# A change to a kernel

A Trainium2 kernel in raw Bass. Each change is traced through the code before it is run; then its result is given, and at the end why.

## The inputs

The reference program's inputs, by name, type and shape:

~~~text
x: float32 [6250, 256]
src: int32 [100000]
dst: int32 [100000]
edge_attr_4: float32 [100000, 4]
edge_attr_8: float32 [100000, 8]
node_vec1: float32 [6250, 1]
L0_gnn_W_gc: float32 [256, 256]
L0_gnn_b_gc: float32 [256]
L0_gnn_W_res: float32 [256, 256]
L0_gnn_b_res: float32 [256]
L0_gnn_Wg: float32 [256, 64]
L0_gnn_bg: float32 [64]
L0_gnn_w1: float32 [64, 256, 512]
L0_gnn_b1: float32 [64, 512]
L0_gnn_w2: float32 [64, 512, 256]
L0_gnn_b2: float32 [64, 256]
L0_gnn_gamma: float32 [256]
L0_gnn_beta: float32 [256]
L1_gnn_w_neigh: float32 [256, 256]
L1_gnn_w_self: float32 [256, 256]
L1_gnn_b_self: float32 [256]
L2_gnn_W_conv: float32 [256, 128]
L2_gnn_b_conv: float32 [128]
L2_gnn_W_lin: float32 [128, 256]
L2_gnn_b_lin: float32 [256]
L3_gnn_sc_w0: float32 [64, 64]
L3_gnn_sc_w1: float32 [64, 64]
L3_gnn_lin1_w0: float32 [64, 64]
L3_gnn_lin1_w1: float32 [64, 64]
L3_gnn_fc_w1: float32 [8, 64]
L3_gnn_fc_w2: float32 [64, 256]
L3_gnn_lin2_w00: float32 [64, 64]
L3_gnn_lin2_w01: float32 [64, 64]
L3_gnn_lin2_w10: float32 [64, 64]
L3_gnn_lin2_w11: float32 [64, 64]
~~~

## The kernel

This version passes the check below. Parts that the changes do not touch are left out, as marked.

~~~python
from contextlib import ExitStack
import numpy as np
import concourse.bass as bass
from concourse import mybir
F32 = mybir.dt.float32
I32 = mybir.dt.int32
U32 = mybir.dt.uint32
BF16 = mybir.dt.bfloat16
ALU = mybir.AluOpType
ACT = mybir.ActivationFunctionType
AX_X = mybir.AxisListType.X
ds = bass.ds
N = 6250
E = 100000
D = 256
P = 125
T = N // P
Q = 128
WIN = 128
WPI = 16
WINDOWS = -(-((E + T * (WIN - 1)) // WIN) // WPI) * WPI
# ... lines 22 to 25 left out
GROUPS_W = 8
WG = WINDOWS // GROUPS_W
EC = E // P
X_EXP = 64
HID = 512
CAP = 1024
MT = -(-((2 * N + X_EXP * (Q - 1)) // Q) // 6) * 6
TOK_ROWS = MT * Q
MUL = 64
# ... lines 35 to 39 left out
class Chain:
    def __init__(self, eng, sem, base=0):
        self.eng, self.sem, self.base, self.n = eng, sem, base, 0
    def __call__(self, ins):
        self.n += 1
        ins.then_inc(self.sem, 1)
        self.eng.wait_ge(self.sem, self.base + self.n)
def for_tiles(eng, count, body, ahead=(), ring=2, turns=False):
    def call(f, t, b, turn):
        f(t, b, turn if turns else is_zero(turn))
    def step(t, b, turn, last_b):
        for lead, f in ahead:
            if last_b is None or last_b + lead < ring:
                call(f, t + lead, (b + lead) % ring, turn + (b + lead) // ring)
        call(body, t, b, turn)
# ... lines 55 to 61 left out
    if count > 2 * ring:
        with eng.Fori(1, count // ring - 1) as i:
            for b in range(ring):
                step(ring * i + b, b, i, None)
    for b in range(ring):
        step(count - ring + b, b, count // ring - 1, b)
def staggered(count, *steps):
    most = max(lead for lead, _ in steps)
    for at in range(-most, count):
        for lead, f in steps:
            if 0 <= at + lead < count:
                f(at + lead)
def load_values(eng, row, most):
    return eng.bass.values_load_multi_w_load_instructions(
        row, engines=[eng.engine], min_val=0, max_val=most,
        skip_runtime_bounds_check_because="the table of windows is clamped to these bounds where it is written")[1]
# ... lines 78 to 83 left out
def bc(ap, axis, shape):
    return ap.unsqueeze(axis).broadcast_to(shape)
class Net:
    def __init__(self, nc, ctx, a):
        self.nc, self.a = nc, a
        def sb(name, shape, dt=F32):
            return ctx.enter_context(nc.sbuf_tensor(name, shape, dt))
        self.x = sb("x_res", [P, T, D])
        self.acc_full = sb("acc", [Q, T * 2 * D])
        self.acc = self.acc_full[0:P, :]
        self.src_w = sb("src_w", [Q, WINDOWS], I32)
        self.dst_w = sb("dst_w", [Q, WINDOWS])
        self.win_tab = sb("win_tab", [1, 2 * WINDOWS], I32)
        self.ident = sb("ident", [Q, Q])
        self.iota_i = sb("iota_i", [Q, MT])
        self.first_edge = sb("first_edge", [WG, GROUPS_W], I32)
        self.base_col = sb("base_col", [WG, GROUPS_W])
        self.below = sb("below", [P, T])
        self.flag = sb("flag", [1, 1], I32)
# ... lines 103 to 105 left out
        self.b2_parts = dram(nc, "b2_parts", [3, X_EXP, D], BF16)
        self.edge_rows = dram(nc, "edge_rows", [EPAD, ROW])
        self.ones = sb("ones", [Q, Q])
        self.tri = sb("tri", [Q, Q])
        self.deg_out = sb("deg_out", [P, T])
        self.deg_in = sb("deg_in", [P, T])
        self.ra = sb("ra", [P, T])
        self.rb = sb("rb", [P, T])
        self.root_out = sb("root_out", [P, T])
        self.root_in = sb("root_in", [P, T])
        self.root_loop = sb("root_loop", [P, T])
        self.mean_in = sb("mean_in", [P, T])
        self.rc = sb("rc", [P, T])
        self.rstd = sb("rstd", [P, T])
        self.nmr = sb("nmr", [P, T])
        self.eps = sb("eps", [Q, 1])
        self.bank = [ctx.enter_context(nc.psum_tensor(f"bank{i}", [Q, 512], F32)) for i in range(8)]
        self.used = []
    def acc_view(self, width):
        return self.acc[:, 0:T * width].rearrange("p (t d) -> p t d", d=width)
    def phase(self, name):
        return Phase(self, name)
class Phase:
    def __init__(self, net, name):
        self.net, self.nc, self.name = net, net.nc, name
        self.ctx = ExitStack()
        if len(net.used) > 120:
            self.nc.clear_and_free_semaphores(net.used)
            self.nc.all_engine_barrier()
            net.used = []
    def __enter__(self):
        return self
    def __exit__(self, *e):
        return self.ctx.__exit__(*e)
    def sb(self, name, shape, dt=F32):
        return self.ctx.enter_context(self.nc.sbuf_tensor(f"{self.name}_{name}", shape, dt))
    def sem(self, name):
        sem = self.nc.alloc_semaphore(f"{self.name}_{name}")
        self.net.used.append(sem)
        return sem
    def block(self):
        return self.nc.Block()
def ceil_div(step, dve, out, x, divisor, whole, over):
    step(dve.tensor_scalar(out, x, 1.0 / divisor, None, ALU.mult))
    step(dve.tensor_copy(whole, out))
    step(dve.tensor_copy(over, whole))
    step(dve.tensor_tensor(out, out, over, ALU.subtract))
    step(dve.tensor_scalar(out, out, 0.0, None, ALU.is_gt))
    step(dve.tensor_tensor(out, out, over, ALU.add))
def split_parts(step, dve, parts, whole):
    for k in range(3):
        step(dve.tensor_copy(parts[k], whole))
        if k < 2:
            step(dve.tensor_tensor(whole, whole, parts[k], ALU.subtract))
def split_node(step, dve, ids, tile, lane, whole, size=P):
    step(dve.tensor_copy(lane, ids))
    step(dve.tensor_scalar(whole, lane, 1.0 / size, None, ALU.mult))
    step(dve.tensor_copy(tile, whole))
    step(dve.scalar_tensor_tensor(lane, tile, -float(size), lane, ALU.mult, ALU.add))
    low = whole.bitcast(F32)
    step(dve.tensor_scalar(low, lane, 0.0, None, ALU.is_lt))
    step(dve.tensor_tensor(tile, tile, low, ALU.subtract))
    step(dve.scalar_tensor_tensor(lane, low, float(size), lane, ALU.mult, ALU.add))
    step(dve.tensor_scalar(low, lane, float(size), None, ALU.is_ge))
    step(dve.tensor_tensor(tile, tile, low, ALU.add))
    step(dve.scalar_tensor_tensor(lane, low, -float(size), lane, ALU.mult, ALU.add))
def prepare(net, outb):
    a = net.a
    COLS = 8
    with net.phase("prep") as ph:
        base = net.acc
        ids = [base[:, k * EC:(k + 1) * EC].bitcast(I32) for k in (0, 1)]
        next_dst = base[:, 2 * EC:3 * EC].bitcast(I32)
        tiles, lanes = base[:, 3 * EC:4 * EC], base[:, 4 * EC:5 * EC]
# ... lines 180 to 203 stand in the diff
        s_const, s_x, s_ids = ph.sem("const"), ph.sem("x"), [ph.sem("src"), ph.sem("dst")]
        s_step, s_hot, s_used, s_hist = ph.sem("step"), ph.sem("hot"), ph.sem("used"), ph.sem("hist")
        s_below, s_cnt, s_pairs, s_end = ph.sem("below"), ph.sem("cnt"), ph.sem("pairs"), ph.sem("end")
# ... lines 207 to 251 stand in the diff
                for to, of, rows in ((net.edges, a["edge_index"], 192), (net.attr, a["edge_attr"], 192)):
                    act.dma_start(to.rearrange("(r n) k -> r (n k)", r=rows),
# ... lines 254 to 304 stand in the diff
                step(dve.tensor_copy(lanes_bf[:, :], lanes))
                with dve.Fori(0, EC // COLS // 2) as g:
# ... lines 307 to 346 stand in the diff
    nc, a = net.nc, net.a
    base = net.acc
    dst = base[:, EC:2 * EC].bitcast(I32)
    tiles, lanes = base[:, 2 * EC:3 * EC], base[:, 3 * EC:4 * EC]
    whole, place = base[:, 4 * EC:5 * EC].bitcast(I32), base[:, 5 * EC:6 * EC]
    scal_rows = dram(nc, "scal_rows", [E, 8])
    of_column = "(p c) k -> p c k"
    sources = (a["edge_index"][0:E].rearrange(of_column, c=EC), a["edge_attr"][0:E].rearrange(of_column, c=EC),
               a["edge_attr_8"].rearrange(of_column, c=EC))
    targets = (net.edges, net.attr, scal_rows)
    with net.phase("group") as ph:
        count, offset, junk = ph.sb("count", [P, T]), ph.sb("offset", [P, T]), ph.sb("junk", [P, T])
        to = [ph.sb(f"to{b}", [P, 1], I32) for b in (0, 1)]
        rec = [(ph.sb(f"ids{b}", [P, 2], I32), ph.sb(f"attr{b}", [P, 4]), ph.sb(f"scal{b}", [P, 8])) for b in (0, 1)]
        rows = [ph.sb(f"rows{b}", [P, 8]) for b in (0, 1)]
        cols = [ph.sb(f"cols{b}", [8, P]) for b in (0, 1)]
        s_step, s_count, s_offset, s_place = ph.sem("step"), ph.sem("count"), ph.sem("offset"), ph.sem("place")
        s_rec, s_to, s_sent = [ph.sem("rec0"), ph.sem("rec1")], ph.sem("to"), [ph.sem("sent0"), ph.sem("sent1")]
        s_idle, s_grouped, s_rows = ph.sem("idle"), ph.sem("grouped"), [ph.sem("rows0"), ph.sem("rows1")]
        s_turned, s_flat, s_stored = ph.sem("turned"), ph.sem("flat"), [ph.sem("stored0"), ph.sem("stored1")]
        def unordered(eng):
            return eng.If(eng.value_load(net.flag[0:1, 0:1], min_val=0, max_val=E) > 0)
        with ph.block() as block:
            @block.vector
            def _(dve):
                with unordered(dve):
                    step = Chain(dve, s_step)
                    split_node(step, dve, dst, tiles, lanes, whole)
                    step(dve.tensor_copy(count[:, 0:1], net.below[:, 0:1]))
                    dve.tensor_tensor(count[:, 1:T], net.below[:, 1:T], net.below[:, 0:T - 1],
                                      ALU.subtract).then_inc(s_count, 1)
                    dve.wait_ge(s_offset, 1)
                    dve.tensor_copy(offset[:, :], net.bank[0][0:P, 0:T]).then_inc(s_place, 1)
                    with dve.Fori(0, EC) as c:
                        dve.wait_ge(s_place, 2 * c + 1)
                        dve.scalar_tensor_tensor(junk[:, :], net.iota_i[0:P, 0:T], tiles[:, ds(c, 1)], offset[:, :],
                                                 ALU.is_equal, ALU.mult,
                                                 accum_out=place[:, ds(c, 1)]).then_inc(s_place, 1)
                        dve.wait_ge(s_place, 2 * c + 2)
                        dve.scalar_tensor_tensor(offset[:, :], net.iota_i[0:P, 0:T], tiles[:, ds(c, 1)], offset[:, :],
                                                 ALU.is_equal, ALU.add).then_inc(s_place, 1)
                    dve.wait_ge(s_place, 2 * EC + 1)
                    def stage(t, b, first):
                        if not first:
                            dve.wait_ge(s_sent[b], (t - b) * 24)
                        dve.tensor_copy(to[b][:, :], place[:, ds(t, 1)]).then_inc(s_to, 1)
                    for_tiles(dve, EC, stage)
                    def copy(t, b, first):
                        dve.wait_ge(s_turned, t + 1)
                        if not first:
                            dve.wait_ge(s_stored[b], (t - b) * 8)
                        dve.tensor_copy(cols[b][:, :], net.bank[b][0:8, 0:P]).then_inc(s_flat, 1)
                    for_tiles(dve, EC, copy)
            @block.tensor
            def _(pe):
                with unordered(pe):
                    pe.wait_ge(s_count, 1)
                    pe.matmul(net.bank[0][0:P, 0:T], net.tri[0:P, 0:P], count[:, :], start=True, stop=False,
                              skip_group_check=True)
                    pe.matmul(net.bank[0][0:P, 1:T], net.ones[0:P, 0:P], net.below[:, 0:T - 1], start=False, stop=True,
                              skip_group_check=True).then_inc(s_offset, 1)
                    def turn(t, b, first):
                        pe.wait_ge(s_rows[b], (t - b) * 8 + 16)
                        if not first:
                            pe.wait_ge(s_flat, t - 1)
                        pe.transpose(net.bank[b][0:8, 0:P], rows[b][:, :], net.ident[0:P, 0:P]).then_inc(s_turned, 1)
                    for_tiles(pe, EC, turn)
            @block.sync
            def _(sp):
                with unordered(sp):
                    def load(t, b, first):
                        if not first:
# ... lines 419 to 421 left out
                    for_tiles(sp, EC, load)
                    def load_rows(t, b, first):
                        if not first:
# ... lines 425 to 427 left out
                    for_tiles(sp, EC, load_rows)
            @block.gpsimd
            def _(pool):
                with unordered(pool):
                    def send(t, b, first):
# ... lines 433 to 435 left out
                        for r, target in zip(rec[b], targets):
                            pool.indirect_dma_start(
                                out=target[:, :], out_offset=bass.IndirectOffsetOnAxis(ap=to[b][:, 0:1], axis=0),
                                in_=r[:, :], in_offset=None, bounds_check=E - 1, oob_is_err=False).then_inc(s_sent[b], 16)
                    for_tiles(pool, EC, send)
                    for b in (0, 1):
                        pool.wait_ge(s_sent[b], 24 * EC)
                    pool.sem_inc(s_grouped, 1)
            @block.scalar
            def _(act):
                with unordered(act):
                    def store(t, b, first):
                        act.wait_ge(s_flat, t + 1)
                        act.dma_start(net.scal_t[:, ds(P * t, P)], cols[b][:, :]).then_inc(s_stored[b], 16)
                    for_tiles(act, EC, store)
                    for b in (0, 1):
                        act.wait_ge(s_stored[b], 8 * EC)
def load_windows(net):
    with net.phase("windows") as ph:
        got = [ph.sb(f"got{g}", [WG, 2 * WIN], I32) for g in range(GROUPS_W)]
        src = [ph.sb(f"src{g}", [WG, WIN]) for g in range(GROUPS_W)]
        dst = [ph.sb(f"dst{g}", [WG, WIN]) for g in range(GROUPS_W)]
        s_got, s_flat, s_turned = ph.sem("got"), ph.sem("flat"), ph.sem("turned")
        of_src, of_dst = net.bank[0:2], net.bank[2:4]
        with ph.block() as block:
            @block.gpsimd
            def _(pool):
                for g in range(GROUPS_W):
                    pool.indirect_dma_start(
                        out=got[g][:, :], out_offset=None, in_=net.edges[:, :],
                        in_offset=bass.IndirectOffsetOnAxis(ap=net.first_edge[:, g:g + 1], axis=0)).then_inc(s_got, 16)
            @block.vector
            def _(dve):
                dve.wait_ge(s_got, 16 * GROUPS_W)
                for g in range(GROUPS_W):
                    dve.tensor_copy(src[g][:, :], got[g][:, 0::2]).then_inc(s_flat, 1)
                    dve.tensor_scalar(dst[g][:, :], got[g][:, 1::2], net.base_col[:, g:g + 1], None,
                                      ALU.subtract).then_inc(s_flat, 1)
                dve.wait_ge(s_turned, 2 * GROUPS_W)
# ... lines 475 to 479 left out
            def _(pe):
                for g in range(GROUPS_W):
                    pe.wait_ge(s_flat, 2 * g + 2)
                    k, c = divmod(g, GROUPS_W // 2)
                    for of, to in ((src[g], of_src[k]), (dst[g], of_dst[k])):
                        pe.transpose(to[:, WG * c:WG * (c + 1)], of[:, :], net.ident[0:WG, 0:WG]).then_inc(s_turned, 1)
def node_row(view, t):
    return view[:, ds(t, 1), :].rearrange("p a d -> p (a d)")
STORE = 5
# ... lines 489 to 491 left out
def aggregate(net, tag, table, degrees=False, root=None, shift=None, batches=(0, 0)):
# ... lines 493 to 498 left out
    BANKS = 4
    with net.phase(tag) as ph:
# ... lines 501 to 505 left out
        s_hot, s_sum, s_add = ph.sem("hot"), ph.sem("sum"), ph.sem("add")
        s_ones, s_const, s_root, s_rooted = ph.sem("ones"), ph.sem("const"), ph.sem("root"), ph.sem("rooted")
# ... lines 508 to 516 left out
        first_batch, count = batches
# ... lines 518 to 531 left out
        with ph.block() as block:
# ... lines 533 to 548 left out
            def _(dve):
                def stage(i, r):
                    if r % PER == 0:
                        dve.wait_ge(s_sum, WPI * i + r + PER)
                        dve.tensor_copy(idx[r // PER][:, :].bitcast(F32),
                                        net.src_w[:, ds(WPI * i + r, PER)].bitcast(F32)).then_inc(s_idx, 1)
                def match(i, r):
                    dve.tensor_scalar(hot[r % HOTS][:, :], net.iota_i[:, 0:HOT_W], net.dst_w[:, ds(WPI * i + r, 1)], None,
                                      ALU.is_equal).then_inc(s_hot, 1)
                def add(i, w, tile):
                    dve.wait_ge(s_sum, WPI * i + w + 1 + WPI)
                    dve.wait_ge(s_add, WPI * i + w + BANKS)
                    row, bank = node_row(acc, tile), net.bank[w % BANKS]
                    if degrees:
                        count = net.deg_in[:, ds(tile, 1)]
                        dve.tensor_tensor(count, count, bank[0:P, D:D + 1], ALU.add)
                    dve.tensor_tensor(row, row, bank[0:P, 0:D], ALU.add).then_inc(s_add, 1)
# ... lines 566 to 595 left out
                if shift:
                    dve.wait_ge(s_ones, 16 * loads)
                    dve.tensor_scalar(shift_cols[:, :], net.ones[:, 0:P], shift_c[:, :], None, ALU.mult).then_inc(s_const, 1)
# ... lines 599 to 601 left out
            def _(pe):
                pe.sem_inc(s_sum, WPI)
# ... lines 604 to 607 left out
                if shift:
                    pe.wait_ge(s_const, 1)
                    pe.matmul(side[0:P, 0:D], shift_cols[:, :], shift_w[:, :], start=True, stop=False)
                    pe.matmul(side[0:P, 0:D], net.ones[0:1, 0:P], shift_b[:, :], start=False, stop=True).then_inc(s_root, 1)
# ... lines 612 to 625 left out
                def body(i, tile, last):
                    for w in range(WPI):
# ... lines 628 to 632 left out
                        pe.wait_ge(s_hot, WPI * i + w + 1)
                        pe.wait_ge(s_add, WPI * i + w + 1)
                        pe.wait_ge(s_msg[w], 16 * i + 16)
                        pe.matmul(net.bank[w % BANKS][0:P, 0:sums], hot[w % HOTS][:, 0:P], msg[w][:, :],
                                  start=True, stop=True).then_inc(s_sum, 1)
# ... lines 638 to 647 left out
            def _(act):
                def hidden(j):
# ... lines 650 to 652 left out
                    act.activation(hid[j % 2][:, :], zb[0:MUL, 0:BATCH * Q], ACT.Silu, scale=8 ** -0.5).then_inc(s_hid, 1)
                def keep(j, c):
# ... lines 655 to 660 left out
                    act.activation(to[:, :, 1, :], of[:, :, 1, :], ACT.Copy).then_inc(s_made, 1)
                def body(i, tile, last):
                    for j in (2 * i, 2 * i + 1):
# ... lines 664 to 667 left out
                        if j % 2 == 0 and root and tile and not to_x:
                            act.wait_ge(s_root, i + 1)
                            act.activation(node_root(net, i), side[0:P, 0:D], ACT.Copy).then_inc(s_rooted, 1)
                iterations(act, body)
            @block.sync
            def _(sp):
# ... lines 674 to 696 left out
                for b in (0, 1):
                    sp.wait_ge(s_kept[b], 16 * (count // 2))
# ... lines 699 to 703 left out
def table_stage(net, tag, table, load, stage, products, scale, make_w=None, by=None, keep=True, clear=None,
                clear_sums=False, init=False, after=None):
    RING = 2 * STORE
    with net.phase(tag) as ph:
# ... lines 708 to 717 left out
        s_stored, s_clear, s_zero = [ph.sem("stored0"), ph.sem("stored1")], ph.sem("clear"), ph.sem("zero")
        loads = load(None, ph, None)
        acc = net.acc_view(D)
        def cols(t):
# ... lines 722 to 728 left out
        with ph.block() as block:
            @block.sync
            def _(sp):
                load(sp, ph, s_w)
                for g in range(T // STORE):
                    sp.wait_ge(s_emitted, STORE * g + STORE)
                    sp.dma_start(tiles_of(table, STORE * g), out[g % 2][:, :, :]).then_inc(s_stored[g % 2], 16)
# ... lines 736 to 738 left out
            def _(pool):
                if clear is not None:
                    pool.memset(clear, 0.0).then_inc(s_clear, 1)
                if clear_sums:
                    pool.memset(nothing[:, :], 0.0).then_inc(s_zero, 1)
                    pool.wait_ge(s_zero, 1)
                    for t in range(T):
                        pool.wait_ge(s_updated, t + 1)
                        pool.tensor_copy(node_row(acc, t), nothing[:, :]).then_inc(s_clear, 1)
# ... lines 748 to 752 left out
            def _(act):
                def root(t):
                    if last_of_group(t):
                        act.wait_ge(s_aggr, t + 1)
                        act.activation(group(net.rstd, t), mv[:, (t - STORE + 1) % RING:t % RING + 1, 1], ACT.Sqrt,
                                       bias=net.eps[0:P, :]).then_inc(s_root, 1)
# ... lines 759 to 764 left out
                def copy(t):
# ... lines 766 to 768 left out
                    act.activation(cols(t), turned[t % 2][:, 0:2 * P], ACT.Copy).then_inc(s_copied, 1)
                def emit(t):
# ... lines 771 to 775 left out
                    act.activation(slot(t), product[t % 2][0:P, 0:D], ACT.Copy,
                                   scale=1.0 if scale is None else scale[:, t:t + 1]).then_inc(s_emitted, 1)
                if make_w:
                    act.wait_ge(s_made, 1)
                    act.activation(net.got["w"][:, :, :].rearrange("p c n -> p (c n)"), made[:, :], ACT.Copy).then_inc(s_w_ready, 1)
                staggered(T, (9, root), (5, relu), (2, copy), (0, emit))
            @block.tensor
            def _(pe):
                def turn(t):
# ... lines 785 to 787 left out
                    for c in (0, 1):
                        mm = pe.transpose(turned[t % 2][:, c * P:(c + 1) * P], rows[t % STORE][:, c * Q:(c + 1) * Q],
                                          net.ident[0:P, 0:P])
                    mm.then_inc(s_turned, 1)
                def body(t):
# ... lines 793 to 797 left out
                    products(pe, cols(t), product[t % 2], beside[t % 2]).then_inc(s_product, 1)
# ... lines 799 to 833 left out
def node_stage(net, tag, chunks, load, stage, products, finish, steps=0, store=None, before=None, rows_to=None):
    with net.phase(tag) as ph:
        rows = [ph.sb(f"rows{b}", [P, chunks * Q]) for b in (0, 1)]
        cols = [ph.sb(f"cols{b}", [Q, chunks, P]) for b in (0, 1)]
# ... lines 838 to 842 left out
        with ph.block() as block:
# ... lines 844 to 869 left out
            def _(pe):
                def turn(t, b, first):
                    pe.wait_ge(s_staged, t + 1)
                    for c in range(chunks):
                        mm = pe.transpose(turned[b][:, c * P:(c + 1) * P], rows[b][:, c * Q:(c + 1) * Q],
                                          net.ident[0:P, 0:P])
                    mm.then_inc(s_turned, 1)
                def body(t, b, first):
# ... lines 878 to 880 left out
                    products(pe, cols[b], product[b]).then_inc(s_product, 1)
# ... lines 882 to 889 left out
                        ins = dve.tensor_scalar(to, of, net.got["bias"][:, :], None, ALU.add)
# ... lines 891 to 920 left out
def row_of(vector, parts=P):
# ... lines 922 to 924 left out
def experts(net, tokens, outb):
    nc, a = net.nc, net.a
    xm = net.acc_view(D)
    with ExitStack() as ctx:
        def sb(name, shape, dt=F32):
            return ctx.enter_context(nc.sbuf_tensor(f"moe_{name}", shape, dt))
# ... lines 931 to 947 left out
        def products(pe, cols, po):
            for c in (0, 1):
                mm = pe.matmul(po[0:P, 0:X_EXP], cols[:, c, :], net.got["wg"][:, c, :], start=(c == 0), stop=(c == 1))
# ... lines 951 to 956 left out
        with net.phase("rank") as ph:
            counts, col, coli = ph.sb("counts", [P, X_EXP]), ph.sb("col", [X_EXP, 8]), ph.sb("coli", [X_EXP, 1], I32)
            past, tiles_bc, start = ph.sb("past", [X_EXP, MT]), ph.sb("tiles_bc", [X_EXP, P]), ph.sb("start", [P, X_EXP])
# ... lines 960 to 963 left out
            before = ph.sb("before", [P, T, X_EXP])
# ... lines 965 to 969 left out
            s_counts, s_cnt, s_tiles, s_end, s_past = (ph.sem("counts"), ph.sem("cnt"), ph.sem("tiles"),
                                                       ph.sem("end"), ph.sem("past"))
            s_rows, s_diff, s_exp, s_zero = ph.sem("rows"), ph.sem("diff"), ph.sem("exp"), ph.sem("zero")
            small, exp_h, start_h = net.bank[2], net.bank[3], net.bank[4]
            MAP = 4
            slot, slot_i = ph.sb("slot", [P, T, 2]), ph.sb("slot_i", [P, T, 2], I32)
            slot_tile, slot_lane, number = ph.sb("slot_tile", [P, T, 2]), ph.sb("slot_lane", [P, T, 2]), ph.sb("number", [P, T, 2])
            lane_hot = [free[:, b * Q:(b + 1) * Q] for b in range(MAP)]
# ... lines 978 to 980 left out
            s_number, s_lane, s_tile, s_map = ph.sem("number"), ph.sem("lane"), ph.sem("tile"), ph.sem("map")
            by_place = net.bank[5]
            with ph.block() as block:
# ... lines 984 to 990 left out
                def _(pe):
                    flat = mask[:, :, :].rearrange("p t e -> p (t e)")
# ... lines 993 to 1004 left out
                    pe.matmul(small[0:X_EXP, 0:1], counts[:, :], net.ones[0:P, 0:1], start=True, stop=True).then_inc(s_cnt, 1)
                    pe.wait_ge(s_tiles, 1)
                    pe.matmul(small[0:X_EXP, 1:2], net.tri[0:X_EXP, 0:X_EXP], col[:, 1:2], start=True, stop=True)
                    pe.matmul(start_h[0:P, 0:X_EXP], tiles_bc[:, :], net.tri[0:X_EXP, 0:X_EXP],
                              start=True, stop=True).then_inc(s_end, 1)
                    pe.wait_ge(s_past, 1)
                    pe.matmul(exp_h[0:1, 0:MT], net.ones[0:X_EXP, 0:1], past[:, :], start=True, stop=True).then_inc(s_rows, 1)
# ... lines 1012 to 1017 left out
                def _(act):
                    for k, of in chunks:
                        act.wait_ge(s_rank, k + 1)
                        act.activation(total[:, of], net.bank[2 * (k % 4) + 1][0:P, 0:of.stop - of.start],
                                       ACT.Copy).then_inc(s_total, 1)
# ... lines 1023 to 1025 left out
                def _(dve):
# ... lines 1027 to 1031 left out
                    dve.tensor_tensor(diff[:, :], top[:, :, 1], top[:, :, 0], ALU.subtract).then_inc(s_diff, 1)
                    dve.memset(before[:, 0, :], 0.0).then_inc(s_zero, 1)
# ... lines 1034 to 1042 left out
                    for k, of in chunks:
                        dve.wait_ge(s_rank, k + 1)
                        dve.tensor_copy(place[:, of], net.bank[2 * (k % 4)][0:P, 0:of.stop - of.start]).then_inc(s_place, 1)
# ... lines 1046 to 1101 left out
        with net.phase("ffn") as ph:
            R = RING = 6
            KD, KH = D // Q, HID // Q
# ... lines 1105 to 1109 left out
            b2 = [ph.sb(f"b2_{r}", [3, D], BF16) for r in range(R)]
            ones = ph.sb("ones", [3, Q], BF16)
            s_b1, s_ones = ph.sem("b1"), ph.sem("ones")
            rows = [ph.sb(f"rows{r}", [Q, D]) for r in range(R)]
            cols = [ph.sb(f"cols{r}", [Q, KD, Q]) for r in (0, 1)]
# ... lines 1115 to 1122 left out
            with ph.block() as block:
# ... lines 1124 to 1160 left out
                def _(pe):
                    def turn(t, b, turn):
# ... lines 1163 to 1165 left out
                        for c in range(KD):
                            mm = pe.transpose(turned[b % 2][:, c * Q:(c + 1) * Q], rows[b % R][:, c * Q:(c + 1) * Q],
                                              net.ident[:, :])
                        mm.then_inc(s_turned, 1)
                    def up(t, b, turn):
# ... lines 1171 to 1174 left out
                        for j in range(KH):
                            for c in range(KD):
                                mm = pe.matmul(hidden[b % 2][:, j * Q:(j + 1) * Q], w1[b % R][:, c, j * Q:(j + 1) * Q],
# ... lines 1178 to 1191 left out
                def _(act):
                    def body(t, b, turn):
# ... lines 1194 to 1197 left out
                        for j in range(KH):
                            ins = act.activation(hid[b % 2][:, j, :], hidden[b % 2][:, j * Q:(j + 1) * Q], ACT.Gelu,
                                                 bias=b1[:, ds(e, 1), j])
# ... lines 1201 to 1253 left out
def batch_norm(net):
# ... lines 1255 to 1257 left out
    PART = 10
    parts = [slice(t, t + PART) for t in range(0, T, PART)]
    with net.phase("bn") as ph:
        mean, scale = ph.sb("mean", [P, D]), ph.sb("scale", [P, D])
# ... lines 1262 to 1265 left out
        with ph.block() as block:
# ... lines 1267 to 1271 left out
            def _(pe):
                for t in range(T):
                    if t % PART == 0:
                        pe.wait_ge(s_sq, t // PART + 1)
                    mm = pe.matmul(net.bank[1][0:P, 0:D], net.ones[0:P, 0:P], sq[:, t, :], start=(t == 0), stop=(t == T - 1))
# ... lines 1277 to 1309 left out
def tensor_product_edges(net, table):
    acc = net.acc_view(2 * D)
    R, RW, RM, RB = 12, 6, 3, 3
    with net.phase("tp") as ph:
# ... lines 1314 to 1321 left out
        s_hot, s_hots, s_msg, s_sum, s_add = ph.sem("hot"), ph.sem("hots"), ph.sem("msg"), ph.sem("sum"), ph.sem("add")
        banks = net.bank
        with ph.block() as block:
# ... lines 1325 to 1348 left out
            def _(act):
                for w in range(WINDOWS):
# ... lines 1351 to 1355 left out
                    for c in range(3):
                        ins = act.activation(hots[w % RM][:, c, :], hot[w // BLOCK % RB][:, w % BLOCK, :], ACT.Copy,
                                             scale=weight[w % RW][:, 4 * MUL + 1 + c:4 * MUL + 2 + c])
                    ins.then_inc(s_hots, 1)
            @block.tensor
            def _(pe):
                for w in range(WINDOWS):
# ... lines 1363 to 1366 left out
                    pe.matmul(out[:, 0:4, :], hot[w // BLOCK % RB][:, w % BLOCK, :], m[:, 0:4, :], start=True, stop=False,
                              skip_group_check=True)
                    pe.wait_ge(s_hots, w + 1)
                    for c in range(3):
                        mm = pe.matmul(out[:, 4 + c:8:3 - c, :], hots[w % RM][:, c, :], m[:, 4:6 + c:1 + c, :],
# ... lines 1372 to 1409 left out
def gnn_kernel(nc, a, out):
    with ExitStack() as ctx:
        net = Net(nc, ctx, a)
        table0, table1 = dram(nc, "table0", [N, D]), dram(nc, "table1", [N, D])
        table2, table3 = dram(nc, "table2", [N, D]), dram(nc, "table3", [N, D])
        tokens, outb = dram(nc, "tokens", [N, D]), dram(nc, "expert_rows", [2 * N + TOK_ROWS, D])
# ... lines 1416 to 1451 left out
        parts = "p (u c) -> p c u"
# ... lines 1453 to 1577 left out
~~~

## The check

Each version is built for the chip and then run in the instruction-level simulator with its race detector on. The run must end, and the outputs must be finite and agree with the reference within bounds. A version can fail by a data race, a semaphore race, a deadlock, NaN or inf, wrong values, a read of memory that it has not written, or a refusal by the build. The simulator fills memory that was never written with NaN and refuses most reads of bytes that still belong to an earlier tile. The race detector takes semaphore waits and drains, with what follows from them, as order. Queue order serves between TensorE's matmuls and transposes, except in the row-tile case below; on another engine it does not order a compute instruction's write after an earlier compute instruction's read, whatever the distance. It also counts as data races, when nothing orders them, two engines on one PSUM bank and 32-partition quadrant, reads included; two matmuls from different row tiles of one tiling mode into one bank and quadrant; and two Pool instructions in which different Q7 cores both read or both write the same 16 partitions, the cores being counted from each operand's start partition. A wait on an engine's compute instruction covers its earlier compute instructions. Most reads of SBUF or PSUM bytes last written under another tensor's name are refused, padding included.

## Change 1, to the kernel above

~~~diff
--- before.py
+++ after.py
@@ -180,24 +180,29 @@
         whole = base[:, 5 * EC:6 * EC].bitcast(I32)
         dst_f, next_f = base[:, 6 * EC:7 * EC], base[:, 7 * EC:8 * EC]
         junk = base[:, 8 * EC:9 * EC]
-        SCRATCH = 16
+        SCRATCH = 4
         scratch = [base[:, (9 + k) * EC:(10 + k) * EC] for k in range(SCRATCH)]
         tiles_bf, lanes_bf = ph.sb("tiles_bf", [P, EC], BF16), ph.sb("lanes_bf", [P, EC], BF16)
-        iota_bf = ph.sb("iota_bf", [P, P], BF16)
-        lane_hot = [ph.sb(f"lane_hot{k}", [P, COLS, P], BF16) for k in (0, 1)]
-        tile_hot = [ph.sb(f"tile_hot{k}", [P, COLS, T], BF16) for k in (0, 1)]
+        PAIR = COLS // 2
+        numbers = ph.sb("numbers", [P, P, 2], BF16)
+        lane_hot = [ph.sb(f"lane_hot{k}", [P, PAIR, P, 2], BF16) for k in (0, 1)]
+        tile_hot = [ph.sb(f"tile_hot{k}", [P, PAIR, T, 2], BF16) for k in (0, 1)]
         zero_bf = ph.sb("zero_bf", [P, P], BF16)
-        CLEAR = 20
-        zero, s_clear = ph.sb("zero", [P, CLEAR * D]), ph.sem("clear")
+        CLEAR = 5
+        zero, s_clear = net.acc_full[:, T * D:T * D + 2 * N * D // (Q * CLEAR)], ph.sem("clear")
         bounds = ph.sb("bounds", [P, T])
         b2, s_b2, s_b2_split = ph.sb("b2", [X_EXP, D]), ph.sem("b2"), ph.sem("b2_split")
         b2_parts = [ph.sb(f"b2_part{k}", [X_EXP, D], BF16) for k in range(3)]
         below, count = net.below, ph.sb("count", [P, T])
-        bad = ph.sb("bad", [P, 1])
+        bad, sign = ph.sb("bad", [P, 1]), ph.sb("sign", [P, T])
+        tile_row, first_row = ph.sb("tile_row", [1, WINDOWS]), ph.sb("first_row", [1, WINDOWS])
+        of_window = ph.sb("of_window", [WG, 2 * GROUPS_W])
+        s_bad, s_sign, s_dst, s_count, s_told, s_col = ph.sem("bad"), ph.sem("sign"), ph.sem("dst_f"), ph.sem("count"), ph.sem("told"), ph.sem("col")
+        s_mid, s_table, s_base = ph.sem("mid"), ph.sem("table"), ph.sem("base")
         col = ph.sb("col", [T, 8])
         coli = ph.sb("coli", [T, 1], I32)
         past = ph.sb("past", [T, WINDOWS])
-        edge_row = base[0:1, 9 * EC:9 * EC + WINDOWS]
+        edge_row = base[0:1, 14 * EC:14 * EC + WINDOWS]
         first_col = ph.sb("first_col", [WG, GROUPS_W])
         number = ph.sb("number", [WG, GROUPS_W])
         iota_w = ph.sb("iota_w", [T, WINDOWS])
@@ -207,45 +212,70 @@
         s_edge = ph.sem("edge")
         s_past, s_sum, s_copies, s_zero = ph.sem("past"), ph.sem("sum"), ph.sem("copies"), ph.sem("zero")
         hist, tile_h, first_h = net.bank[0], net.bank[1:3], net.bank[3:5]
-        small, by_window = net.bank[5], net.bank[6]
+        small, by_window, flag_h = net.bank[5], net.bank[6], net.bank[7]
         HALF = WINDOWS // 2
         with ph.block() as block:
             @block.gpsimd
             def _(pool):
                 pool.memset(net.ones[:, :], 1.0).then_inc(s_const, 1)
                 pool.memset(net.eps[:, :], LN_EPS).then_inc(s_const, 1)
-                pool.memset(zero[:, :], 0.0).then_inc(s_zero, 1)
                 pool.iota(iota_w[:, :], [[1, WINDOWS]], base=0, channel_multiplier=0,
                           allow_small_or_imprecise_dtypes=True).then_inc(s_const, 1)
                 pool.iota(net.iota_i[:, :], [[1, MT]], base=0, channel_multiplier=0,
                           allow_small_or_imprecise_dtypes=True).then_inc(s_const, 1)
                 pool.iota(number[:, :], [[WIN * WG, GROUPS_W]], base=0, channel_multiplier=WIN,
                           allow_small_or_imprecise_dtypes=True).then_inc(s_const, 1)
+                pool.memset(zero[:, :], 0.0).then_inc(s_zero, 1)
                 pool.wait_ge(s_const, 5)
                 pool.affine_select(out=net.ident[:, :], in_=net.ones[:, :], compare_op=ALU.is_equal, fill=0.0,
                                    base=0, pattern=[[-1, Q]], channel_multiplier=1).then_inc(s_const, 1)
                 pool.affine_select(out=net.tri[:, :], in_=net.ones[:, :], compare_op=ALU.is_ge, fill=0.0,
                                    base=-1, pattern=[[1, Q]], channel_multiplier=-1).then_inc(s_const, 1)
+                pool.wait_ge(s_b2, 16)
+                split_parts(Chain(pool, s_b2_split), pool, [part[:, :] for part in b2_parts], b2[:, :])
+                step = Chain(pool, s_mid)
+                pool.wait_ge(s_below, 1)
+                pool.tensor_copy(count[:, 0:1], below[:, 0:1]).then_inc(s_count, 1)
+                pool.tensor_tensor(count[:, 1:T], below[:, 1:T], below[:, 0:T - 1], ALU.subtract).then_inc(s_count, 1)
+                pool.wait_ge(s_told, 1)
+                ceil_div(step, pool, col[:, 1:2], col[:, 0:1], WIN, coli[:, :], col[:, 2:3])
+                step(pool.tensor_scalar(col[:, 3:4], col[:, 1:2], -float(WIN), None, ALU.mult))
+                pool.tensor_tensor(col[:, 3:4], col[:, 3:4], col[:, 0:1], ALU.add).then_inc(s_pairs, 1)
+                pool.wait_ge(s_told, 2)
+                step(pool.tensor_tensor(col[:, 4:5], col[:, 5:6], col[:, 1:2], ALU.add))
+                pool.tensor_scalar(past[:, :], iota_w[:, :], col[:, 4:5], None, ALU.is_ge).then_inc(s_past, 1)
+                pool.wait_ge(s_told, 7)
+                step(pool.tensor_scalar(edge_row, iota_w[0:1, :], float(WIN), None, ALU.mult))
+                step(pool.tensor_tensor(edge_row, edge_row, first_row[:, :], ALU.add))
+                pool.tensor_scalar(net.win_tab[0:1, WINDOWS:2 * WINDOWS], edge_row, float(E), None, ALU.min)
+                pool.tensor_scalar(net.win_tab[0:1, 0:WINDOWS], tile_row[:, :], float(T - 1), None, ALU.min)
+                step(pool.tensor_tensor(first_col[:, :], number[:, :], of_window[:, 0:GROUPS_W], ALU.add))
+                pool.tensor_scalar(net.first_edge[:, :], first_col[:, :], float(E), None, ALU.min)
+                pool.tensor_scalar(net.base_col[:, :], of_window[:, GROUPS_W:2 * GROUPS_W], float(T - 1), float(P),
+                                   ALU.min, ALU.mult)
             @block.sync
             def _(sp):
                 dst, tail = a["dst"], (P - 1) * EC
+                sp.dma_start(b2[:, :], a["L0_gnn_b2"][:, :]).then_inc(s_b2, 16)
                 sp.dma_start(ids[1], dst.rearrange("(p c) -> p c", c=EC)).then_inc(s_ids[1], 16)
                 sp.dma_start(next_dst[0:P - 1, :],
                              dst[1:tail + 1].rearrange("(p c) -> p c", c=EC)).then_inc(s_ids[1], 16)
                 sp.dma_start(next_dst[P - 1:P, 0:EC - 1], dst[tail + 1:E].unsqueeze(0)).then_inc(s_ids[1], 16)
                 sp.dma_start(next_dst[P - 1:P, EC - 1:EC], dst[E - 1:E].unsqueeze(0)).then_inc(s_ids[1], 16)
                 sp.dma_start(ids[0], a["src"].rearrange("(p c) -> p c", c=EC)).then_inc(s_ids[0], 16)
-                sp.dma_start(net.x[:, :, :], a["x"].rearrange("(t p) d -> p t d", p=P)).then_inc(s_x, 16)
-                sp.dma_start(b2[:, :], a["L0_gnn_b2"][:, :]).then_inc(s_b2, 16)
+                of_x = a["x"].rearrange("(t p) d -> p t d", p=P)
+                for parts in (slice(0, 112), slice(112, P)):
+                    sp.dma_start(net.x[parts, :, :], of_x[parts, :, :]).then_inc(s_x, 16)
                 sp.wait_ge(s_zero, 2)
-                for g in range(2 * T // CLEAR):
-                    sp.dma_start(outb[CLEAR * P * g:CLEAR * P * (g + 1), :].rearrange("(p r) d -> p (r d)", p=P),
-                                 zero[:, :]).then_inc(s_clear, 16)
+                flat = outb[0:2 * N, :].rearrange("n d -> (n d)").rearrange("(p r) -> p r", p=Q)
+                size = 2 * N * D // (Q * CLEAR)
+                for g in range(CLEAR):
+                    sp.dma_start(flat[:, g * size:(g + 1) * size], zero[:, :]).then_inc(s_clear, 16)
                 sp.wait_ge(s_b2_split, 5)
                 for k in range(3):
                     sp.dma_start(net.b2_parts[k], b2_parts[k][:, :]).then_inc(s_clear, 16)
-                sp.wait_ge(s_clear, 16 * (2 * T // CLEAR) + 48)
-                sp.wait_ge(s_x, 16)
+                sp.wait_ge(s_clear, 16 * CLEAR + 48)
+                sp.wait_ge(s_x, 32)
             @block.scalar
             def _(act):
                 act.wait_ge(s_ids[1], 64)
@@ -254,51 +284,38 @@
                                   of.rearrange("(r n) k -> r (n k)", r=rows)).then_inc(s_copies, 16)
                 act.dma_start(net.scal_t.rearrange("k (r n) -> (k r) n", r=32),
                               a["edge_scal_t"].rearrange("k (r n) -> (k r) n", r=32)).then_inc(s_copies, 16)
+                act.wait_ge(s_dst, 2)
+                for b in range(T):
+                    if b >= SCRATCH:
+                        act.wait_ge(s_sign, b - SCRATCH + 1)
+                    act.activation(scratch[b % SCRATCH], dst_f, ACT.Sign, bias=bounds[:, b:b + 1], scale=-1.0,
+                                   accum_out=sign[:, b:b + 1]).then_inc(s_sign, 1)
+                act.wait_ge(s_sign, T)
+                act.activation(below[:, :], sign[:, :], ACT.Copy, bias=EC / 2, scale=0.5).then_inc(s_below, 1)
+                act.wait_ge(s_cnt, 2)
+                act.activation(col[:, 0:1], small[0:T, 0:1], ACT.Copy).then_inc(s_told, 1)
+                act.wait_ge(s_end, 1)
+                act.activation(col[:, 5:6], small[0:T, 1:2], ACT.Copy).then_inc(s_told, 1)
+                act.wait_ge(s_sum, 4 + 2 * GROUPS_W)
+                for k in (0, 1):
+                    of = slice(k * HALF, (k + 1) * HALF)
+                    act.activation(tile_row[:, of], tile_h[k][0:1, 0:HALF], ACT.Copy).then_inc(s_told, 1)
+                    act.activation(first_row[:, of], first_h[k][0:1, 0:HALF], ACT.Copy).then_inc(s_told, 1)
+                act.activation(of_window[:, :], by_window[0:WG, 0:2 * GROUPS_W], ACT.Copy).then_inc(s_told, 1)
                 act.wait_ge(s_copies, 48)
             @block.vector
             def _(dve):
                 step = Chain(dve, s_step)
                 dve.memset(zero_bf[:, :], 0.0).then_inc(s_zero, 1)
                 dve.wait_ge(s_const, 7)
-                dve.tensor_copy(iota_bf[:, :], net.iota_i[0:P, 0:P])
-                step(dve.tensor_scalar(bounds[:, :], net.iota_i[0:P, 0:T], float(P), float(P), ALU.mult, ALU.add))
+                dve.tensor_copy(numbers[:, :, :], bc(net.iota_i[0:P, 0:P], 2, [P, P, 2]))
+                dve.tensor_scalar(bounds[:, :], net.iota_i[0:P, 0:T], float(P), float(P) - 0.5, ALU.mult, ALU.add).then_inc(s_dst, 1)
                 dve.wait_ge(s_ids[1], 64)
-                dve.tensor_copy(next_f, next_dst)
-                step(dve.tensor_copy(dst_f, ids[1]))
-                for b in range(T):
-                    if b >= SCRATCH:
-                        dve.wait_ge(s_below, b - SCRATCH + 1)
-                    dve.tensor_scalar(scratch[b % SCRATCH], dst_f, bounds[:, b:b + 1], 0.0, ALU.is_lt, ALU.add,
-                                      accum_out=below[:, b:b + 1]).then_inc(s_below, 1)
-                dve.wait_ge(s_below, T)
-                dve.tensor_copy(count[:, 0:1], below[:, 0:1])
-                dve.tensor_tensor(count[:, 1:T], below[:, 1:T], below[:, 0:T - 1], ALU.subtract)
+                dve.tensor_copy(dst_f, ids[1]).then_inc(s_dst, 1)
+                step(dve.tensor_copy(next_f, next_dst))
+                dve.wait_ge(s_dst, 2)
                 step(dve.tensor_tensor(junk, dst_f, next_f, ALU.is_gt))
-                dve.tensor_reduce(bad[:, :], junk, AX_X, ALU.add).then_inc(s_below, 1)
-                dve.wait_ge(s_cnt, 2)
-                dve.tensor_copy(net.flag[:, :], small[0:1, 2:3])
-                step(dve.tensor_copy(col[:, 0:1], small[0:T, 0:1]))
-                ceil_div(step, dve, col[:, 1:2], col[:, 0:1], WIN, coli[:, :], col[:, 2:3])
-                dve.scalar_tensor_tensor(col[:, 3:4], col[:, 1:2], -float(WIN), col[:, 0:1],
-                                         ALU.mult, ALU.add).then_inc(s_pairs, 1)
-                dve.wait_ge(s_end, 1)
-                step(dve.tensor_tensor(col[:, 4:5], small[0:T, 1:2], col[:, 1:2], ALU.add))
-                dve.tensor_scalar(past[:, :], iota_w[:, :], col[:, 4:5], None, ALU.is_ge).then_inc(s_past, 1)
-                dve.wait_ge(s_sum, 4 + 2 * GROUPS_W)
-                for k in (0, 1):
-                    of = slice(k * HALF, (k + 1) * HALF)
-                    dve.tensor_scalar(net.win_tab[0:1, of], tile_h[k][0:1, 0:HALF], float(T - 1), None, ALU.min)
-                    dve.scalar_tensor_tensor(edge_row[:, of],
-                                             iota_w[0:1, of], float(WIN), first_h[k][0:1, 0:HALF],
-                                             ALU.mult, ALU.add).then_inc(s_edge, 1)
-                dve.wait_ge(s_edge, 2)
-                dve.tensor_scalar(net.win_tab[0:1, WINDOWS:2 * WINDOWS], edge_row[:, :], float(E), None, ALU.min)
-                step(dve.tensor_tensor(first_col[:, :], number[:, :], by_window[0:WG, 0:GROUPS_W], ALU.add))
-                dve.tensor_scalar(net.first_edge[:, :], first_col[:, :], float(E), None, ALU.min)
-                dve.tensor_scalar(net.base_col[:, :], by_window[0:WG, GROUPS_W:2 * GROUPS_W], float(T - 1), float(P),
-                                  ALU.min, ALU.mult)
-                dve.wait_ge(s_b2, 16)
-                split_parts(Chain(dve, s_b2_split), dve, [part[:, :] for part in b2_parts], b2[:, :])
+                dve.tensor_reduce(bad[:, :], junk, AX_X, ALU.add).then_inc(s_bad, 1)
                 dve.wait_ge(s_ids[0], 16)
                 split_node(step, dve, ids[0], tiles, lanes, whole)
                 dve.tensor_copy(tiles_bf[:, :], tiles)
@@ -307,40 +324,52 @@
                     for k in (0, 1):
                         dve.wait_ge(s_used, 2 * g + 1 + k)
                         cols = ds(COLS * (2 * g + k), COLS)
-                        dve.tensor_tensor(lane_hot[k][:, :, :], bc(lanes_bf[:, cols], 2, [P, COLS, P]),
-                                          bc(iota_bf[:, :], 1, [P, COLS, P]), ALU.is_equal).then_inc(s_hot, 1)
-                        dve.tensor_tensor(tile_hot[k][:, :, :], bc(tiles_bf[:, cols], 2, [P, COLS, T]),
-                                          bc(iota_bf[:, 0:T], 1, [P, COLS, T]), ALU.is_equal).then_inc(s_hot, 1)
+                        of_lane = lanes_bf[:, cols].rearrange("p (g k) -> p g k", k=2)
+                        of_tile = tiles_bf[:, cols].rearrange("p (g k) -> p g k", k=2)
+                        dve.tensor_tensor(lane_hot[k][:, :, :, :], bc(of_lane, 2, [P, PAIR, P, 2]),
+                                          bc(numbers[:, :, :], 1, [P, PAIR, P, 2]), ALU.is_equal).then_inc(s_hot, 1)
+                        dve.tensor_tensor(tile_hot[k][:, :, :, :], bc(of_tile, 2, [P, PAIR, T, 2]),
+                                          bc(numbers[:, 0:T, :], 1, [P, PAIR, T, 2]), ALU.is_equal).then_inc(s_hot, 1)
+                dve.wait_ge(s_cnt, 2)
+                dve.tensor_copy(net.flag[:, :], flag_h[0:1, 0:1])
                 dve.wait_ge(s_hist, 1)
                 dve.tensor_scalar(net.deg_out[:, :], hist[0:P, 0:T], 1.0, None, ALU.max)
             @block.tensor
             def _(pe):
+                def counts():
+                    pe.wait_ge(s_count, 2)
+                    pe.wait_ge(s_bad, 1)
+                    pe.matmul(small[0:T, 0:1], count[:, :], net.ones[0:P, 0:1], start=True, stop=True).then_inc(s_cnt, 1)
+                    pe.matmul(flag_h[0:1, 0:1], bad[:, :], net.ones[0:P, 0:1], start=True, stop=True).then_inc(s_cnt, 1)
+                def ends():
+                    pe.wait_ge(s_pairs, 1)
+                    pe.matmul(small[0:T, 1:2], net.tri[0:T, 0:T], col[:, 1:2], start=True, stop=True).then_inc(s_end, 1)
+                def windows():
+                    pe.wait_ge(s_past, 1)
+                    for k in (0, 1):
+                        of = past[:, k * HALF:(k + 1) * HALF]
+                        pe.matmul(tile_h[k][0:1, 0:HALF], net.ones[0:T, 0:1], of, start=True, stop=True).then_inc(s_sum, 1)
+                        pe.matmul(first_h[k][0:1, 0:HALF], col[:, 3:4], of, start=True, stop=True).then_inc(s_sum, 1)
+                    for g in range(GROUPS_W):
+                        of = past[:, WG * g:WG * (g + 1)]
+                        pe.matmul(by_window[0:WG, g:g + 1], of, col[:, 3:4], start=True, stop=True).then_inc(s_sum, 1)
+                        pe.matmul(by_window[0:WG, GROUPS_W + g:GROUPS_W + g + 1], of, net.ones[0:T, 0:1],
+                                  start=True, stop=True).then_inc(s_sum, 1)
                 pe.wait_ge(s_const, 7)
-                pe.wait_ge(s_below, T + 1)
-                pe.matmul(small[0:T, 0:1], count[:, :], net.ones[0:P, 0:1], start=True, stop=True).then_inc(s_cnt, 1)
-                pe.matmul(small[0:1, 2:3], bad[:, :], net.ones[0:P, 0:1], start=True, stop=True).then_inc(s_cnt, 1)
-                pe.wait_ge(s_pairs, 1)
-                pe.matmul(small[0:T, 1:2], net.tri[0:T, 0:T], col[:, 1:2], start=True, stop=True).then_inc(s_end, 1)
-                pe.wait_ge(s_past, 1)
-                for k in (0, 1):
-                    of = past[:, k * HALF:(k + 1) * HALF]
-                    pe.matmul(tile_h[k][0:1, 0:HALF], net.ones[0:T, 0:1], of, start=True, stop=True).then_inc(s_sum, 1)
-                    pe.matmul(first_h[k][0:1, 0:HALF], col[:, 3:4], of, start=True, stop=True).then_inc(s_sum, 1)
-                for g in range(GROUPS_W):
-                    of = past[:, WG * g:WG * (g + 1)]
-                    pe.matmul(by_window[0:WG, g:g + 1], of, col[:, 3:4], start=True, stop=True).then_inc(s_sum, 1)
-                    pe.matmul(by_window[0:WG, GROUPS_W + g:GROUPS_W + g + 1], of, net.ones[0:T, 0:1],
-                              start=True, stop=True).then_inc(s_sum, 1)
                 pe.wait_ge(s_zero, 2)
                 pe.matmul(hist[0:P, 0:T], zero_bf[:, :], zero_bf[:, 0:T], start=True, stop=False,
                           skip_group_check=True).then_inc(s_used, 2)
-                with pe.Fori(0, EC // COLS // 2) as g:
-                    for k in (0, 1):
-                        pe.wait_ge(s_hot, 4 * g + 2 + 2 * k)
-                        for j in range(COLS):
-                            mm = pe.matmul(hist[0:P, 0:T], lane_hot[k][:, j, :], tile_hot[k][:, j, :],
-                                           start=False, stop=False, skip_group_check=True)
-                        mm.then_inc(s_used, 1)
+                for first, last, between in ((0, 26, counts), (26, 34, ends), (34, 42, windows), (42, EC // COLS // 2, None)):
+                    with pe.Fori(first, last) as g:
+                        for k in (0, 1):
+                            pe.wait_ge(s_hot, 4 * g + 2 + 2 * k)
+                            for j in range(COLS):
+                                mm = pe.matmul(hist[0:P, 0:T], lane_hot[k][:, j // 2, :, j % 2],
+                                               tile_hot[k][:, j // 2, :, j % 2],
+                                               start=False, stop=False, skip_group_check=True)
+                            mm.then_inc(s_used, 1)
+                    if between:
+                        between()
                 pe.matmul(hist[0:P, 0:T], zero_bf[:, :], zero_bf[:, 0:T], start=False, stop=True,
                           skip_group_check=True).then_inc(s_hist, 1)
 def group_edges(net):
~~~

### Trace

1. Hunks in order.
 - Buffers: `SCRATCH` 16→4; `iota_bf` becomes `numbers [P, P, 2]`; `lane_hot`/`tile_hot` become pair layouts; `zero` becomes a slice of `acc_full`; `sign`, `tile_row`, `first_row`, `of_window` and nine semaphores are new; `edge_row` moves to `14 * EC`.
 - PSUM: `flag_h` is bank 7.
 - Pool: the zero memset moves down; Pool gains the b2 split, the differences of `below` and the window arithmetic.
 - SP: b2 loads first, x loads in two parts, the clear uses 128 partitions.
 - ACT: counts by Sign with `accum_out`, and evacuates PSUM.
 - DVE: loses those jobs, builds paired one-hots and writes the flag after its loop.
 - PE: the histogram is split into four loops with `counts`, `ends`, `windows` between them.

2. Layout inside `acc`. EC = 800. Scratch covers columns 9·800 = 7200 to 13·800 = 10400. WINDOWS: 106350 // 128 = 830, rounded up to 832. `edge_row` covers 11200 to 12032. `zero` starts at T·D = 12800 and holds 2·6250·256 / (128·5) = 5000 columns, ending at 17800 of 25600. Nothing overlaps. Both names are views of one tensor, so no read crosses a tensor name. The 20480-byte standalone `zero` is gone, against two rows of 3328 bytes and little else, so space shrinks.

3. Clearing `outb`. 12500·256 = 3200000 elements over 128 partitions is 25000 each, and `g` = 0..4 takes 5000 each, covering 0 to 25000. SP waits on `s_zero` 2: one from Pool's memset, one from DVE's `zero_bf`. Completion is 16·5 + 48, matching five clears and three b2 stores. The two x parts, 112 and 13 partitions, give 32, which is awaited in full. The Trainium skill's DMA page warns that intermediate counts of a shared semaphore prove nothing; only full totals are awaited here, for clears and x alike.

4. Is the Sign count right? `bounds` is 125(t+1) − 0.5, and Sign(bounds − dst) is never Sign(0) for integer ids. A sum over 800 edges is 2·below − 800, and `bias=EC / 2, scale=0.5` gives below exactly. ACT waits `s_dst` 2: bounds gives one, `dst_f` the other, both from DVE. At b = 4 it waits `s_sign` 1, so slot 0 is finished before reuse; at b = 49 it waits 46, the completion of b = 45, which is slot 1 = 49 % 4. All fifty signs are awaited before the Copy into `below`. The bias of Sign is a [P, 1] SBUF operand and that of Copy an immediate, both forms ACTIVATE takes.

5. DVE start. `numbers` has no increment of its own; does the loop read it safely? The next instruction increments `s_dst`, and DVE itself executes `dve.wait_ge(s_dst, 2)` before `junk`, which covers the earlier instruction. `next_f` goes through `step`. `bad` raises `s_bad`, which PE awaits. The bf16 values go only to 124 and are exact.

6. One-hots. `of_lane` is [P, 4, 2], unsqueezed at axis 2 to [P, 4, 125, 2], with free steps 2, 0, 1. `numbers` unsqueezed at axis 1 has steps 0, 2, 1. Does three free dimensions fit tensor_tensor? The Trainium skill describes that layout as three 3-D patterns, and the operand encoding holds step/count pairs with the partitions counted separately, so three fit. Eight edges land at (j // 2, j % 2), which is the original column order; PE reads `lane_hot[k][:, j // 2, :, j % 2]` with element step 2, contracting the same edge on both sides. The output shapes are [125, 125] weights and [125, 50] moving.

7. Ring of two. DVE waits `s_used` 2g+1+k. At g = 0 this needs 1 and 2; the opening matmul gives 2. At g = 26, k = 0 it needs 53: 2 plus 51 finished batches, so batch (25, 0) is done. At g = 49, k = 1 it needs 100. PE waits `s_hot` 4g+2+2k, at g = 49, k = 1 that is 200 of 200. The four ranges 0–26, 26–34, 34–42, 42–50 cover EC // COLS // 2 = 50.

8. Can the inserted waits form a cycle? `counts` needs `s_count` 2 (Pool after `s_below`) and `s_bad`. Pool first waits `s_b2`, a DMA at the head of SP's list; SP later waits `s_b2_split` 5, which Pool's three copies and two subtractions produce. `s_below` needs only ACT and the early DVE copies, which do not wait on PE. Then `counts` → told 1 → `s_pairs` → `ends` → told 2 → `s_past` → `windows` → `s_sum` 4 + 16 = 20 → told 2 + 4 + 1 = 7 → Pool's tail. DVE meanwhile only waits for PE batches, and its `s_cnt` wait stands after its loop, when both increments follow trip 25. No cycle closes.

9. PSUM. Histogram stays in bank 0; `small` is 5, the windows use 1–4 and 6, the flag 7. `start=True` in those banks clears only their own `has_written` bits, so the open sum in bank 0 survives. Does PE write bank 5 while ACT reads it? `ends` waits `s_pairs`, which follows told 1, ACT's read. ACT's second read follows `s_end`. The K = 125 and K = 50 matmuls into bank 5 differ in rows used, but the same `s_pairs` chain has the first complete. Banks 1–4 and 6 are read after all twenty matmuls. Bank 7 is read after `s_cnt` 2 and bank 0 after `s_hist`. No collision remains.

10. Pool legality and order. Pool never names a bank: `tile_row`, `first_row`, `of_window` and `col` are SBUF copies made by ACT, respecting the rule that GpSimd cannot reach PSUM. Consecutive Pool instructions are not a barrier between cores, but every dependent pair goes through `step` or a semaphore, except `col[:, 3:4]` → add, which follows a `step`. `past` reads `col[:, 4:5]` after a step. The two `count` writes and the two `win_tab` writes touch disjoint columns, and all operands start at partition 0, so each core stays on its own partitions. `iota_w` and `number` are covered by `s_const` 5.

11. Arithmetic on Pool. `ceil_div` is correct with either rounding of the integer copy: 0.7 rounded to 1 leaves −0.3 and yields 1; truncated to 0 it yields 1. Column 3 becomes −128·pairs + edges, as before. `edge_row` = 128·w + first, then min with E; `first_edge` and `base_col` repeat the old formulas. `of_window` takes all sixteen written columns. Every removed DVE wait has a counterpart; `s_edge` merely goes unused.

12. Tail: `net.flag`, `win_tab`, `first_edge` and `base_col` are read in later phases. They are unawaited inside the block, and the block's end has to order them; its body is not printed. The earlier DVE writes of these names also ended without a semaphore.

13. Weighing: no printed line yields a fault. The riskiest new access is the shared use of bank 5 between PE and ACT within the running histogram, closed by `pe.wait_ge(s_pairs, 1)`; next is the three-dimensional one-hot operand, which fits. The residual risk is builder acceptance of the Pool and ACT forms. The forecast is a pass.

Verdict before the run: it passes the check (chance of passing: 85 in 100).

### Result

The version passed the check.

## Why change 1 passed

A near version deadlocked:

~~~text
DeadlockException: Deadlock detected!
simulate(): machine quiescent with 24 timeline(s) still parked — deadlock:
  core 0 I-112305: parked on SemWait { wait: SyncWait { sync_type: semaphore, id: 118, ant_name: Some("prep_used"), wait_mode: sem_ge_reg, wait_value: None, wait_reg: Some("DVE_tmp_289") }, receive_overhead_ns: 11 }
  core 0 I-117: parked on SemWait { wait: SyncWait { sync_type: semaphore, id: 128, ant_name: Some("prep_zero"), wait_mode: sem_ge_imm, wait_value: Some(2), wait_reg: None }, receive_overhead_ns: 0 }
[cut]
~~~

From that version to this one:

~~~diff
--- before.py
+++ after.py
@@ -226,4 +226,5 @@
                 pool.iota(number[:, :], [[WIN * WG, GROUPS_W]], base=0, channel_multiplier=WIN,
                           allow_small_or_imprecise_dtypes=True).then_inc(s_const, 1)
+                pool.memset(zero[:, :], 0.0).then_inc(s_zero, 1)
                 pool.wait_ge(s_const, 5)
                 pool.affine_select(out=net.ident[:, :], in_=net.ones[:, :], compare_op=ALU.is_equal, fill=0.0,
@@ -253,5 +254,4 @@
                 pool.tensor_scalar(net.base_col[:, :], of_window[:, GROUPS_W:2 * GROUPS_W], float(T - 1), float(P),
                                    ALU.min, ALU.mult)
-                pool.memset(zero[:, :], 0.0).then_inc(s_zero, 1)
             @block.sync
             def _(sp):
~~~

Waits must not form a cycle; the rule comes from the code and the deadlock message. The place that could most easily have broken is `s_zero`. PE stops at `pe.wait_ge(s_zero, 2)` before the opening `hist` matmul, and SP waits for the same count. One increment comes from DVE's `zero_bf`, the other from `pool.memset(zero[:, :], 0.0).then_inc(s_zero, 1)`. Here that memset precedes `pool.wait_ge(s_const, 5)`, so Pool issues it before any wait.

In the near version it was Pool's last instruction, behind `pool.wait_ge(s_told, 1)`. ACT gives that increment only after `act.wait_ge(s_cnt, 2)`. The `s_cnt` increments come from `counts()`, which PE reaches only after its `s_zero` wait and the first `Fori`. PE, Pool and ACT therefore wait in a ring.

The message fits: I-117 is parked on `prep_zero` for value 2, which is PE or SP. I-112305 is parked on `prep_used` with a DVE register, so it is likely DVE's loop, starved of the opening matmul's `s_used` increments. The two versions differ only in where the memset stands.

On a chip. No chip run of this version is shown, and a pass in the simulator leaves that open.

The trace in hindsight. The forecast was right. Step 8 should have decided it, but its walk omits `pe.wait_ge(s_zero, 2)`, the wait that closed the near version's ring. Step 3 names both `s_zero` increments without asking when Pool reaches its one.

False, step 8: "Pool first waits `s_b2`"; `pool.wait_ge(s_const, 5)` comes first. "needs only ACT and the early DVE copies": `bounds` also waits for Pool's `s_const` 7, and `dst_f` for SP's dst loads, `s_ids[1]` 64. "only waits for PE batches": DVE also waits for SP's `s_ids[0]` 16 before its loop.

False, step 10: the `col[:, 3:4]` add is no exception, since the write before it goes through `step`; and ACT copies only columns 0 and 5 of `col`, the others being Pool's own. False, step 12: the `win_tab` writes are awaited inside the block, since Pool's `step` on `first_col` follows them and a wait on an engine's compute instruction covers its earlier compute instructions; the earlier DVE writes were likewise covered by later `step` waits. For `net.flag`, `first_edge` and `base_col`, step 12 rests on the block's end, which is not printed. The pass settles that doubt and the operand acceptance of steps 6 and 10 for the checker only.

To carry over. When work moves to another engine whose list now waits on results of a consumer, check that every increment this consumer waits for first stands ahead of those waits in the list, as the zero memset does here.
